# A change to a kernel

A Trainium2 kernel in Tile. Each change is traced through the code before it is run; then its result is given, and at the end why.

## The inputs

From the reference program:

~~~python
kernel_name = 'mk_conv_attn_hybrid_d4_conv_nhwc128_c1eae9'
~~~

The reference program's inputs, by name, type and shape:

~~~text
x: float32 [2, 64, 64, 128]
L0_conv_W_in: float32 [512, 128]
L0_conv_conv_w: float32 [256, 1, 3, 3]
L0_conv_conv_b: float32 [256]
L0_conv_x_proj_w: float32 [4, 40, 256]
L0_conv_dt_proj_w: float32 [4, 256, 8]
L0_conv_dt_proj_b: float32 [4, 256]
L0_conv_A_logs: float32 [1024, 16]
L0_conv_Ds: float32 [1024]
L0_conv_ln_w: float32 [256]
L0_conv_ln_b: float32 [256]
L0_conv_W_out: float32 [128, 256]
L1_conv_kernel: float32 [3, 3, 128, 128]
L1_conv_bias: float32 [128]
L1_conv_offset_w: float32 [3, 3, 128, 18]
L1_conv_offset_b: float32 [18]
L2_attn_W_in: float32 [128, 512]
L2_attn_W_delta: float32 [256, 256]
L2_attn_W_B: float32 [256, 256]
L2_attn_W_C: float32 [256, 256]
L2_attn_W_out: float32 [256, 128]
L2_attn_A: float32 [256, 256]
L2_attn_D: float32 [256]
L2_ffn_sigma: float32 [16]
L2_ffn_phi: float32 [4096, 16]
L2_ffn_M_u: float32 [4, 3, 128, 128]
L2_ffn_M_phi_plus: float32 [4, 16, 128, 128]
L2_ffn_M_phi_minus: float32 [4, 16, 128, 128]
L2_ffn_log_weights: float32 [4]
L2_ffn_gumbel: float32 [4]
L3_attn_Wq: float32 [128, 128]
L3_attn_bq: float32 [128]
L3_attn_Wk: float32 [128, 128]
L3_attn_bk: float32 [128]
L3_attn_Wv: float32 [128, 128]
L3_attn_bv: float32 [128]
L3_ffn_gate_w: float32 [64, 128]
L3_ffn_gate_b: float32 [64]
L3_ffn_weight1: float32 [64, 129, 512]
L3_ffn_weight2: float32 [64, 513, 128]
~~~

## The kernel

This version passes the check below. Parts that the changes do not touch are left out, as marked.

~~~python
from contextlib import ExitStack
import numpy as np
import concourse.bass as bass
import concourse.tile as tile
from concourse import mybir
from concourse.masks import make_identity
F32 = mybir.dt.float32
I32 = mybir.dt.int32
BF16 = mybir.dt.bfloat16
AF = mybir.ActivationFunctionType
ALU = mybir.AluOpType
AX = mybir.AxisListType
PSUM = bass.MemoryType.PSUM
DRAM = bass.MemoryType.DRAM
P = 128
B, HH, WW, C = 2, 64, 64, 128
L = HH * WW
NT = B * L // P
NTB = L // P
N = 512
# ... lines 21 to 26 left out
TS = 67
class Ctx:
# ... lines 29 to 41 left out
        at, n = PV[name]
        return self.pv[:, at : at + n]
    def r(self, name):
        at, n = RV[name]
        return self.rv[:, at : at + n]
    def copy(self, out, in_):
        self.turn ^= 1
        if self.turn:
            self.nc.vector.tensor_copy(out, in_)
        else:
            self.nc.scalar.copy(out, in_)
def rsqrt(nc, pool, out, var, eps, shape, tag):
    v = pool.tile(shape, F32, name=f"{tag}_v", tag=f"{tag}_v")
    s = pool.tile(shape, F32, name=f"{tag}_s", tag=f"{tag}_s")
    nc.vector.tensor_scalar(v, var, eps, None, ALU.add)
    nc.scalar.activation(s, v, AF.Sqrt)
    nc.vector.reciprocal(out, s)
    nc.vector.tensor_tensor(s, out, out, ALU.mult)
    nc.vector.tensor_tensor(s, s, v, ALU.mult)
    nc.vector.tensor_scalar(s, s, -0.5, 1.5, ALU.mult, ALU.add)
    nc.vector.tensor_tensor(out, out, s, ALU.mult)
def to_channels(k, ps, out, tile_of, n):
    for g in range(0, n, 4):
# ... lines 65 to 67 left out
        k.copy(out[:, g * P : (g + 4) * P], pt)
def layernorm(k, pool, ps, t0, n, tag, xn=None, xt=None):
# ... lines 70 to 77 left out
    def normalised(i):
        if xn is not None:
# ... lines 80 to 82 left out
        nc.vector.tensor_scalar(o, k.X[:, t0 + i, :], mv[:, i, 0:1], rs[:, i : i + 1], ALU.subtract, ALU.mult)
        return o
    if xt is None:
        for i in range(n):
            normalised(i)
    else:
        to_channels(k, ps, xt, normalised, n)
def groupnorm(k, pool, ps, gmat, xt, tag):
# ... lines 91 to 93 left out
    for i in range(8):
        nc.vector.bn_stats(st[:, i, :], xt[:, i * N : (i + 1) * N])
# ... lines 96 to 102 left out
    nc.vector.tensor_tensor(q, q, q, ALU.mult)
    nc.vector.tensor_tensor(q, q, mv[:, 1:2], ALU.add)
# ... lines 105 to 108 left out
    nc.vector.tensor_scalar(xt, xt, mg, rs, ALU.subtract, ALU.mult)
# ... lines 110 to 114 left out
def layer0(k):
    tc, nc, ins, X = k.tc, k.nc, k.ins, k.X
    T = N
    NC = L // T
    with ExitStack() as es:
        enter = es.enter_context
        cst = enter(tc.tile_pool(name="l0c", bufs=1))
        big = enter(tc.tile_pool(name="l0b", bufs=1))
        dr = enter(tc.tile_pool(name="l0d", bufs=1, space=DRAM))
# ... lines 124 to 129 left out
        for a in (0, 32, 64):
            nc.vector.tensor_copy(sel[a : a + 16], k.ident[a : a + 16, a : a + 16].unsqueeze(2).to_broadcast([16, 16, P]))
# ... lines 132 to 136 left out
        nc.scalar.activation(an.rearrange("p a n -> p (a n)"), k.v("a_log"), AF.Exp)
        nc.vector.tensor_scalar(an, an, -1.0, None, ALU.mult)
        dd = cst.tile([P, 8, P], F32, name="dd")
        for i in range(8):
            nc.vector.tensor_scalar(dd[:, i, :], k.ident, k.v("ds")[:, i : i + 1], None, ALU.mult)
# ... lines 142 to 144 left out
        for b in range(B):
            Xb = X[:, b * NTB : (b + 1) * NTB, :]
            with ExitStack() as e2:
                pre = e2.enter_context(tc.tile_pool(name=f"l0p{b}", bufs=1))
                wk = e2.enter_context(tc.tile_pool(name=f"l0w{b}", bufs=3))
                ps = e2.enter_context(tc.tile_pool(name=f"l0ps{b}", bufs=6, space=PSUM))
                gmat = pre.tile([P, P], F32, name="gmat")
                nc.sync.dma_start(out=gmat, in_=ins["gmat"])
                w_in = pre.tile([P, 512], F32, name="w_in")
                nc.sync.dma_start(out=w_in, in_=ins["w_in0"])
                xt = pre.tile([P, L], F32, name="xt")
                to_channels(k, ps, xt, lambda i: Xb[:, i, :], NTB)
                groupnorm(k, pre, ps, gmat, xt, "gn")
                for h in range(2):
                    for q in range(8):
                        pz = ps.tile([P, N], F32, name="pz", tag="ps")
                        nc.tensor.matmul(pz, w_in[:, 256 + h * P : 256 + (h + 1) * P], xt[:, q * N : (q + 1) * N], start=True, stop=True)
# ... lines 162 to 165 left out
                for j in range(18):
                    nc.vector.tensor_scalar(dw[:, j, :], k.ident, k.v("conv_w")[:, j : j + 1], None, ALU.mult)
                for h in range(2):
                    xp = pre.tile([P, 66, 66], F32, name="xp", bufs=2)
                    zero_frame(nc, xp)
                    for q in range(8):
                        px = ps.tile([P, N], F32, name="px", tag="ps")
                        nc.tensor.matmul(px, w_in[:, h * P : (h + 1) * P], xt[:, q * N : (q + 1) * N], start=True, stop=True)
                        k.copy(xp[:, 1 + 8 * q : 9 + 8 * q, 1:65], px.rearrange("p (h w) -> p h w", w=WW))
# ... lines 175 to 180 left out
            with ExitStack() as e2:
                ch = e2.enter_context(tc.tile_pool(name=f"l0h{b}", bufs=2))
                sm = e2.enter_context(tc.tile_pool(name=f"l0s{b}", bufs=1))
                wk = e2.enter_context(tc.tile_pool(name=f"l0k{b}", bufs=3))
                bcp = e2.enter_context(tc.tile_pool(name=f"l0e{b}", bufs=2, space=DRAM))
                ps = e2.enter_context(tc.tile_pool(name=f"l0ys{b}", bufs=1, space=PSUM))
                pc_ = e2.enter_context(tc.tile_pool(name=f"l0yc{b}", bufs=1, space=PSUM))
                pa = e2.enter_context(tc.tile_pool(name=f"l0ya{b}", bufs=4, space=PSUM))
                py = e2.enter_context(tc.tile_pool(name=f"l0yp{b}", bufs=1, space=PSUM))
                stt = sm.tile([P, 16, 2], F32, name="stt")
                def prologue(kk, c, got):
                    uc = ch.tile([P, 2, T], F32, name="uc")
                    for h in range(2):
                        if kk % 2:
                            src = U[:, h, :].rearrange("p (g i w j) -> p w g j i", g=4, i=16, w=4)[:, c // 2, 2 * (c % 2) : 2 * (c % 2) + 2]
                            for g in range(2):
                                nc.scalar.copy(uc[:, h, g * 256 : (g + 1) * 256].rearrange("p (j i) -> p j i", j=16), src[:, g])
                        else:
                            src = U[:, h, (c // 2) * 1024 : (c // 2 + 1) * 1024].rearrange("p (i w j) -> p w i j", i=16, w=4)
                            for g in range(2):
                                nc.scalar.copy(uc[:, h, g * 256 : (g + 1) * 256].rearrange("p (i j) -> p i j", i=16), src[:, 2 * (c % 2) + g])
                        yield
                    px = ps.tile([P, N], F32, name="pd", tag="ps")
# ... lines 204 to 207 left out
                    nc.scalar.copy(xd, px)
# ... lines 209 to 211 left out
                    nc.scalar.copy(cs, xd[:80])
                    dt = ch.tile([P, 2, T], F32, name="dt")
                    du = ch.tile([P, 2, T], F32, name="du")
                    e = sm.tile([P, 2, T], F32, name="e")
                    u = sm.tile([P, 2, T], F32, name="u")
                    for h in range(2):
                        bias = k.v("dt_b")[:, kk * 2 + h : kk * 2 + h + 1]
                        pd = ps.tile([P, N], F32, name="pd", tag="ps")
                        nc.tensor.matmul(pd, w_dt[96:104, kk, h * P : (h + 1) * P], xd[96:104, :], start=True, stop=True)
                        yield
                        if h == 0:
                            r = sm.tile([80, T], F32, name="r")
                            nc.gpsimd.tensor_tensor(r, xd[:80], cs, ALU.subtract)
                        nc.scalar.activation(e[:, h, :], pd, AF.Abs, bias=bias)
                        nc.scalar.activation(dt[:, h, :], pd, AF.Relu, bias=bias)
                    yield
                    nc.scalar.copy(cs[32:64], r[32:64])
                    nc.scalar.copy(cs[64:80], r[64:80])
                    nc.scalar.activation(e, e, AF.Exp, scale=-1.0)
# ... lines 231 to 234 left out
                    nc.gpsimd.tensor_tensor(dt, dt, e, ALU.add)
                    nc.scalar.copy(cs[64:80], r[64:80])
                    nc.scalar.activation(e, u, AF.Ln)
                    yield
                    nc.gpsimd.tensor_scalar(u, u, -1.0, None, ALU.add)
# ... lines 240 to 242 left out
                    nc.gpsimd.tensor_tensor(dt, dt, e, ALU.add)
                    yield
                    nc.gpsimd.tensor_tensor(du, dt, uc, ALU.mult)
                    got.append((uc, bc, cs, dt, du))
                todo = [(kk, ci) for kk in (0, 2, 1, 3) for ci in range(NC)]
                at = lambda i: (todo[i][0], NC - 1 - todo[i][1] if todo[i][0] >= 2 else todo[i][1])
                ready = []
                for _ in prologue(*at(0), ready):
# ... lines 251 to 259 left out
                def add_up(kk, c, yp):
                    for h in range(2):
                        if kk % 2:
                            o = Y[:, h, :].rearrange("p (i w) -> p w i", w=WW)[:, 8 * c : 8 * (c + 1), :]
                            nc.vector.tensor_tensor(o, yp[:, h, :].rearrange("p (w i) -> p w i", w=8), o, ALU.add)
                        else:
                            o = Y[:, h, c * T : (c + 1) * T]
                            if kk == 0:
                                nc.scalar.copy(o, yp[:, h, :])
                            else:
                                nc.vector.tensor_tensor(o, yp[:, h, :], o, ALU.add)
                with tc.manual_schedule():
                    rows, pcn, last, save = spread(ready[0][1], 0), c_row(ready[0][2], 0), None, None
                    for it, (kk, ci) in enumerate(todo):
                        c = at(it)[1]
                        uc, bc, cs, dt, du = ready.pop()
                        steps = prologue(*at(it + 1), ready) if it + 1 < len(todo) else iter(())
                        s_ = slice(None, None, -1) if kk >= 2 else slice(None)
                        for n in range(16):
                            if n % 4 == 0:
                                br = rows
                            S = wk.tile([P, 2, T], F32, name="S", bufs=4)
                            nc.gpsimd.tensor_tensor(S, du, br[:, n % 4, :].unsqueeze(1).to_broadcast([P, 2, T]), ALU.mult)
                            for h in range(2):
                                dA = pa.tile([P, T], F32, name="dA")
                                nc.scalar.activation(dA, dt[:, h, :], AF.Exp, scale=an[:, kk * 2 + h, n : n + 1])
                                init = 0.0 if ci == 0 else stt[:, n, h : h + 1]
                                nc.vector.tensor_tensor_scan(S[:, h, s_], dA[:, s_], S[:, h, s_], init, ALU.mult, ALU.add)
                            if save is not None:
                                nc.scalar.copy(*save)
                                save = None
                            if ci < NC - 1:
                                save = stt[:, n, :], (S[:, :, 0] if kk >= 2 else S[:, :, T - 1])
                            if n == 0:
                                if last is not None:
# ... lines 295 to 300 left out
                            nc.vector.tensor_tensor(M, S, pcn.unsqueeze(1).to_broadcast([P, 2, T]), ALU.mult)
                            next(steps, None)
                            if n == 14:
                                for _ in steps:
# ... lines 305 to 307 left out
                            elif ready:
                                pcn = c_row(ready[0][2], 0)
                            if n % 4 == 2:
                                if n < 14:
                                    rows = spread(bc, n // 4 + 1)
                                elif ready:
                                    rows = spread(ready[0][1], 0)
# ... lines 315 to 317 left out
            with ExitStack() as e2:
                wk = e2.enter_context(tc.tile_pool(name=f"l0f{b}", bufs=2))
                ps = e2.enter_context(tc.tile_pool(name=f"l0fs{b}", bufs=6, space=PSUM))
                for q in range(8):
                    s = slice(q * N, (q + 1) * N)
                    zt = wk.tile([P, 2, N], F32, name="zt")
                    nc.sync.dma_start(out=zt, in_=zs[:, :, b * L + q * N : b * L + (q + 1) * N].rearrange("h p t -> p h t"))
# ... lines 325 to 336 left out
                    for h in range(2):
                        o = Y[:, h, s]
                        nc.vector.scalar_tensor_tensor(o, o, k.v("ln_w")[:, h : h + 1], rs, ALU.mult, ALU.mult)
                        nc.vector.scalar_tensor_tensor(o, o, k.v("ln_b")[:, h : h + 1], zt[:, h, :], ALU.add, ALU.mult)
# ... lines 341 to 345 left out
                    nc.vector.tensor_tensor(o, po.rearrange("p (a c) -> p a c", c=C), o, ALU.add)
def zero_table(k, pool, table):
    nc = k.nc
    row = B * TS * 4
    z = pool.tile([P, row], F32, name="zero")
    nc.gpsimd.memset(z, 0.0)
    flat = table.rearrange("a c -> (a c)").rearrange("(p g f) -> p g f", p=P, f=row)
    nc.gpsimd.dma_start(out=flat, in_=z.unsqueeze(1).to_broadcast([P, TS, row]))
def layer1(k, table):
    tc, nc, ins, X = k.tc, k.nc, k.ins, k.X
    with ExitStack() as es:
        enter = es.enter_context
        cst = enter(tc.tile_pool(name="l1c", bufs=1))
# ... lines 359 to 362 left out
        with ExitStack() as e2:
            pre = e2.enter_context(tc.tile_pool(name="l1p", bufs=1))
            ps = e2.enter_context(tc.tile_pool(name="l1ps", bufs=6, space=PSUM))
# ... lines 366 to 372 left out
            for b in range(B):
                xt = pre.tile([P, L], F32, name="xt1")
                to_channels(k, ps, xt, lambda i: X[:, b * NTB + i, :], NTB)
                xp = pre.tile([P, 66, 66], F32, name="xp1", bufs=2)
                zero_frame(nc, xp)
                groupnorm(k, pre, ps, gmat, xt, "gn1")
                nc.gpsimd.tensor_copy(xp[:, 1:65, 1:65], xt.rearrange("p (h w) -> p h w", w=WW))
                xk = pre.tile([P, NTB, C], F32, name="xk")
                for g in range(0, NTB, 4):
                    pt = ps.tile([P, N], F32, name="pt1", tag="ps")
                    for j in range(4):
                        nc.tensor.transpose(pt[:, j * P : (j + 1) * P], xt[:, (g + j) * P : (g + j + 1) * P], k.ident)
                    k.copy(xk[:, g : g + 4, :].rearrange("p a c -> p (a c)"), pt)
# ... lines 386 to 393 left out
                for q in range(8):
# ... lines 395 to 398 left out
                    k.copy(ot[:, q * N : (q + 1) * N], po[:18, :])
                for g in range(0, NTB, 16):
# ... lines 401 to 403 left out
                    nc.vector.tensor_tensor(
                        off[:, b * NTB + g : b * NTB + g + 16, :],
                        pt[:, : 16 * 18].rearrange("p (a o) -> p a o", o=18),
                        k.r("offset_b").unsqueeze(1).to_broadcast([P, 16, 18]),
                        ALU.add,
# ... lines 409 to 416 left out
            for a in range(2):
                nc.vector.tensor_tensor(pt, base[:, a], offs[:, a], ALU.add)
# ... lines 419 to 423 left out
                nc.vector.tensor_scalar(rest[:, a], frac[:, a], -1.0, 1.0, ALU.mult, ALU.add)
                nc.vector.tensor_scalar(cell[:, a], tf, -2.0, 64.0, ALU.max, ALU.min)
            for b in range(B):
                s = slice(b * NTB, (b + 1) * NTB)
                nc.vector.tensor_scalar(cell[:, 0, s], cell[:, 0, s], float(TS), float((b * TS + 2) * TS + 2), ALU.mult, ALU.add)
            nc.vector.tensor_tensor(tf, cell[:, 0], cell[:, 1], ALU.add)
            nc.vector.tensor_copy(idx, tf.rearrange("p t o -> p (t o)"))
            for j in range(4):
                wy = (frac if j // 2 else rest)[:, 0]
                wx = (frac if j % 2 else rest)[:, 1]
                nc.vector.tensor_tensor(wt[:, :, j], wy.rearrange("p t o -> p (t o)"), wx.rearrange("p t o -> p (t o)"), ALU.mult)
        with ExitStack() as e2:
            gp = e2.enter_context(tc.tile_pool(name="l1g", bufs=3))
            wk = e2.enter_context(tc.tile_pool(name="l1w", bufs=2))
            ps = e2.enter_context(tc.tile_pool(name="l1gs", bufs=6, space=PSUM))
            po_ = e2.enter_context(tc.tile_pool(name="l1go", bufs=2, space=PSUM))
            for t in range(NT):
# ... lines 441 to 449 left out
                nc.vector.tensor_tensor(
                    V,
                    G.rearrange("p o (q c) -> p (o q) c", c=C),
                    wt[:, t * 9 : (t + 1) * 9, :].rearrange("p o q -> p (o q)").unsqueeze(2).to_broadcast([P, 36, C]),
                    ALU.mult,
                )
                vt = wk.tile([P, 9 * P], F32, name="vt")
                for g, n in ((0, 4), (4, 4), (8, 1)):
# ... lines 458 to 461 left out
                    nc.scalar.copy(vt[:, g * P : (g + n) * P], pv[:, : n * P])
# ... lines 463 to 466 left out
                nc.vector.tensor_tensor(X[:, t, :], po, X[:, t, :], ALU.add)
def norm_tokens(k, rs, sh):
    tc, nc, X = k.tc, k.nc, k.X
    with tc.tile_pool(name="l2n", bufs=1) as pre:
# ... lines 471 to 476 left out
        nc.vector.scalar_tensor_tensor(sh, mv[:, :, 0], -1.0, rs, ALU.mult, ALU.mult)
DW = 257
def mixing_weights(k, dr, es):
# ... lines 480 to 482 left out
    cst = es.enter_context(tc.tile_pool(name="f2c", bufs=1))
    wp = es.enter_context(tc.tile_pool(name="f2w", bufs=2))
    def work():
# ... lines 486 to 490 left out
        nc.vector.tensor_tensor(y4, k.r("log_w"), k.r("gumbel"), ALU.add)
        nc.vector.tensor_reduce(one[:, 0:1], y4, AX.X, ALU.max)
        nc.vector.tensor_scalar(y4, y4, one[:, 0:1], None, ALU.subtract)
        nc.scalar.activation(y4, y4, AF.Exp)
        nc.vector.tensor_reduce(one[:, 0:1], y4, AX.X, ALU.add)
        nc.vector.reciprocal(one[:, 1:2], one[:, 0:1])
        nc.vector.tensor_scalar(y4, y4, one[:, 1:2], None, ALU.mult)
# ... lines 498 to 505 left out
        nc.vector.tensor_tensor(w4, w4, y4, ALU.add)
# ... lines 507 to 510 left out
        for i in range(2):
# ... lines 512 to 514 left out
            nc.vector.tensor_tensor(iv, iv, src, ALU.mult)
            nc.vector.tensor_tensor(iv, iv, rt, ALU.add)
            nc.vector.tensor_scalar(sg, iv, 0.5, None, ALU.mult)
            src = sg
        def segments(out, m):
            nc.vector.tensor_scalar(out[:, 3], m[:, 0], w4[:, 0:1], None, ALU.mult)
            for i in range(1, 4):
                nc.vector.scalar_tensor_tensor(out[:, 3 - i], m[:, i], w4[:, i : i + 1], out[:, 4 - i], ALU.mult, ALU.add)
        mu = cst.tile([P, 4, 3 * C], F32, name="mu")
        nc.sync.dma_start(out=mu.rearrange("d i (t e) -> d i t e", e=C), in_=ins["mu2"].rearrange("i t d e -> d i t e"))
        mus = cst.tile([P, 4, 3 * C], F32, name="mus")
        segments(mus, mu)
        nc.sync.dma_start(out=mdr.rearrange("g d e -> d g e"), in_=mus)
        for f in range(16):
            m = wp.tile([P, 4, 2, C], F32, name="m")
            nc.sync.dma_start(out=m[:, :, 0, :], in_=ins["mpp2"][:, f].rearrange("i d e -> d i e"))
            nc.sync.dma_start(out=m[:, :, 1, :], in_=ins["mpm2"][:, f].rearrange("i d e -> d i e"))
            s = wp.tile([P, 4, 2, C], F32, name="smf")
            segments(s, m)
            nc.vector.tensor_scalar(s, s, sg[:, f : f + 1], None, ALU.mult)
            w = wp.tile([P, 4, 2, C], F32, name="wf")
            nc.vector.tensor_tensor(w[:, :, 0], s[:, :, 0], s[:, :, 1], ALU.add)
            nc.vector.tensor_tensor(w[:, :, 1], s[:, :, 0], s[:, :, 1], ALU.subtract)
            nc.sync.dma_start(out=wdr[:, f].rearrange("g d e -> d g e"), in_=w.rearrange("d g l e -> d g (l e)"))
        return wdr, mdr
    return work
def layer2(k, x1, x3, rs, sh, wdr, mdr):
    tc, nc, ins = k.tc, k.nc, k.ins
    T = N
    NB = T // P
    NCH = L // T
# ... lines 546 to 563 stand in the diff
        x2 = enter(tc.tile_pool(name="l2x", bufs=1, space=DRAM)).tile([B * L, C], F32, name="x2")
        w_in = cst.tile([P, 512], F32, name="w_in2")
        nc.sync.dma_start(out=w_in, in_=ins["w_in2"])
        a_t = cst.tile([P, 2, 256], F32, name="a_t")
        w_o = cst.tile([P, 2, C], F32, name="w_o2")
# ... lines 569 to 574 stand in the diff
        ur = cst.tile([P, 2, 16, C], F32, name="ur")
        halo = cst.tile([P, 2], F32, name="halo")
        def chunk(x, b, c):
# ... lines 578 to 584 stand in the diff
            pt = ps.tile([P, N], F32, name="pt", tag="ps")
            for j in range(NB):
                i = b * NTB + c * NB + j
                o = sm.tile([P, C], F32, name="xn", bufs=2)
                nc.scalar.activation(o, xi[:, j, :], AF.Identity, bias=sh[:, i : i + 1], scale=rs[:, i : i + 1])
# ... lines 590 to 596 stand in the diff
            for h in range(2):
                px = ps.tile([P, N], F32, name="px2", tag="ps")
# ... lines 599 to 611 stand in the diff
                        nc.tensor.matmul(pw, w[:, i, h * P : (h + 1) * P], xs[:, i, :], start=i == 0, stop=i == 1)
                    yield
                    if what == 0:
                        d = sm.tile([P, N], F32, name="d", tag="s2")
                        nc.scalar.copy(d, pw)
                        nc.sync.dma_start(out=drow[h * P : (h + 1) * P, :], in_=d)
                    elif what == 1:
# ... lines 619 to 639 stand in the diff
                ze = zt.rearrange("p q (a e) -> p q a e", e=DG)
                nc.gpsimd.tensor_tensor(ze, yv[:, q2 : q2 + 2], ze, ALU.mult)
                yield
                yield
                pt = ps.tile([P, N], F32, name="pty", tag="ps")
                for q in range(2):
                    for h in range(2):
                        nc.tensor.transpose(pt[:, (2 * q + h) * P : (2 * q + h + 1) * P], zt[:, q, h * P : (h + 1) * P], k.ident)
                yield
                yt = sm.tile([P, 2, 2, P], F32, name="yt2", tag="s2")
                nc.scalar.copy(yt.rearrange("p q h t -> p (q h t)"), pt)
                yield
                po = ps.tile([P, N], F32, name="po3", tag="ps")
# ... lines 653 to 662 stand in the diff
            yield
            yield
            st = sm.tile([P, NB, 6], F32, name="stf")
            mv = sm.tile([P, NB, 2], F32, name="mvf")
            v = sm.tile([P, NB, 4], F32, name="vf")
            for i in range(NB):
                nc.vector.bn_stats(st[:, i, :], xu[:, i, :])
            for i in range(NB):
                nc.vector.bn_aggr(mv[:, i, :], st[:, i, :])
            yield
            va, r, t, m = (v[:, :, i] for i in range(4))
            nc.gpsimd.tensor_scalar(va, mv[:, :, 1], 1e-5, None, ALU.add)
            yield
            nc.scalar.activation(t, va, AF.Sqrt)
            yield
            nc.vector.reciprocal(r, t)
            nc.gpsimd.tensor_tensor(t, r, r, ALU.mult)
            nc.gpsimd.tensor_tensor(t, t, va, ALU.mult)
            nc.gpsimd.tensor_scalar(t, t, -0.5, 1.5, ALU.mult, ALU.add)
            nc.gpsimd.tensor_tensor(r, r, t, ALU.mult)
            nc.gpsimd.tensor_tensor(m, mv[:, :, 0], r, ALU.mult)
            nc.gpsimd.tensor_scalar(m, m, -1.0, None, ALU.mult)
            yield
            yield
            for i in range(NB):
                nc.scalar.activation(xu[:, i, :], xu[:, i, :], AF.Identity, bias=v[:, i, 3:4], scale=v[:, i, 1:2])
            yield
            pt = ps.tile([P, N], F32, name="ptf", tag="ps")
            for i in range(NB):
                nc.tensor.transpose(pt[:, i * P : (i + 1) * P], xu[:, i, :], k.ident)
            yield
            xc = sm.tile([P, 2 + T], F32, name="xc")
            if c == 0:
                nc.gpsimd.memset(xc[:, 0:2], 0.0)
            else:
                nc.scalar.copy(xc[:, 0:2], halo)
            nc.scalar.copy(xc[:, 2:], pt)
            nc.scalar.copy(halo, xc[:, T:])
            yield
            pr = ps.tile([P, 2, 2, C], F32, name="pr", tag="ps")
            for a in range(2):
                for i in range(NB):
                    nc.tensor.matmul(pr[64 - 64 * (i % 2) : 128 - 64 * (i % 2), a, i // 2, :], perm[:, a, :], xu[:, i, :], start=True, stop=True)
            yield
            nc.scalar.copy(ur[:, :, 2 * c : 2 * c + 2, :], pr)
            box["xc"] = xc
            yield
        def convolve(b, c, lo, hi, box):
# ... lines 711 to 717 left out
            def load_h(i):
                if i < len(hq):
                    f, o, s, n = hq[i]
                    t = fp.tile([P, 3 * P + DW], F32, name="hk")
                    row = ins["phi2"][f, o, 0:1]
                    at = t0 - (s + n - 1) * P + PAD - P
                    nc.sync.dma_start(out=t[:, : (n - 1) * P + DW], in_=bass.AP(row.tensor, row.offset + at, [[1, P], [1, (n - 1) * P + DW]]))
                    hs[i] = t
            def load_d(i):
                if near and i < len(todo):
                    f, o = todo[i]
                    t = fp.tile([P, DW], F32, name="hd")
                    row = ins["phi2"][f, o, 0:1]
                    nc.sync.dma_start(out=t, in_=bass.AP(row.tensor, row.offset + PAD - P, [[1, P], [1, DW]]))
                    ds[i] = t
            def load_m(f):
                if f < 16:
                    ms[f] = fp.tile([P, 2, C], F32, name="mw", bufs=2)
                    nc.sync.dma_start(out=ms[f], in_=wdr[seg, f].rearrange("d (l e) -> d l e", e=C))
            load_m(0)
            for i in range(2):
                load_h(i)
                load_d(i)
            yield
            yield
            if "acc" not in box:
                box["acc"] = pc.tile([P, 2, 256], F32, name="acc")
                box["first"] = True
            acc = box["acc"]
# ... lines 747 to 753 stand in the diff
                f, o, e = late
                nc.tensor.matmul(acc.rearrange("p a s -> p (a s)"), ms[f][:, o, :], e, start=box["first"], stop=False)
                box["first"] = False
            for ui, (f, o) in enumerate(todo):
                load_d(ui + 2)
                pe = pf.tile([P, 2, 256], F32, name="pef")
                mm = []
                for s, n in past:
                    for a in range(2):
                        for j in range(s, s + n):
                            mm.append((hi_, a, j, (s + n - 1 - j) * P, 256))
                    hi_ += 1
                if near:
                    for a in range(2):
                        mm += [(None, a, 2 * c, 0, 256), (None, a, 2 * c + 1, 0, 128)]
                last_h = None
                for i, (hk, a, j, at, n) in enumerate(mm):
                    if hk is not None and hk != last_h:
                        load_h(hk + 2)
                        last_h = hk
                    par, shift = (a, 0) if o == 0 else (1 - a, 1 - a)
                    h = ds[ui] if hk is None else hs[hk]
                    nc.tensor.matmul(pe[:, a, 256 - n :], ur[:, par, j, :], h[:, at + 1 - shift : at + 1 - shift + n], start=i == 0, stop=i + 1 == len(mm))
                    if i == min(3, len(mm) - 1):
                        if late is not None:
                            mix()
                            late = None
                            if o == 1:
                                load_m(f + 1)
                        yield
                        if full is not None:
                            late, full = evict(), None
                    elif i % 4 == 3 and i + 1 < len(mm):
                        yield
                if len(mm) > 4:
                    yield
                full = f, o, pe
                if ui == 1:
                    load_m(1)
            for _ in range(2):
                yield
                if late is not None:
                    mix()
                late, full = evict() if full is not None else None, None
            yield
            if late is not None:
                mix()
            yield
        def finish(b, c, box):
# ... lines 803 to 810 stand in the diff
                for i in range(3):
                    nc.tensor.matmul(acc[:, a, :], mw[:, i * C : (i + 1) * C], xc[:, 2 + a - i : 2 + a - i + 511 : 2], start=False, stop=a == 1 and i == 2)
            yield
            o = sm.tile([P, T], F32, name="of", tag="s2b")
            nc.scalar.copy(o.rearrange("p (s a) -> p a s", a=2), acc)
            yield
# ... lines 817 to 822 stand in the diff
            yield
        todo = [(b, c) for b in range(B) for c in range(NCH)]
        boxes = {i: {} for i in todo}
        rows, Ss, ready, side, back = {}, {}, {}, [], []
        def step(q):
            while q:
# ... lines 829 to 834 stand in the diff
                row = rp.tile([P, R, T], F32, name="row")
                nc.sync.dma_start(out=row, in_=ready[i][3][r * R : (r + 1) * R, :].partition_broadcast(P))
                rows[i, r] = row
        def make_inputs(r):
            i, r = divmod(r, 256 // R)
            if i < len(todo):
# ... lines 841 to 863 stand in the diff
                pass
            ready[0] = got.pop()
# ... lines 866 to 898 stand in the diff
                        busy = bool(side)
                        step(side)
                        if busy and not side and gi < 12:
                            b_, c_ = todo[i - 1]
                            box = boxes[b_, c_]
                            back += [inputs(b_, c_, box), convolve(b_, c_, 0 if b_ == 0 else 2 * c_, 2 * c_ + 2, box), finish(b_, c_, box)]
                            if b_ == 1 and c_ + 1 < NCH:
                                back.append(convolve(b_, c_ + 1, 0, 2 * c_ + 2, boxes[b_, c_ + 1]))
                        if got:
                            ready[i + 1] = got.pop()
                        if not side or (back and back[0].gi_code is convolve.__code__):
# ... lines 910 to 921 stand in the diff
                    pass
def layer3a(k):
    tc, nc, ins, X = k.tc, k.nc, k.ins, k.X
    with ExitStack() as es:
        enter = es.enter_context
        cst = enter(tc.tile_pool(name="a3c", bufs=1))
        pool = enter(tc.tile_pool(name="a3p", bufs=2))
        wk = enter(tc.tile_pool(name="a3w", bufs=4))
        ps = enter(tc.tile_pool(name="a3ps", bufs=6, space=PSUM))
        pk = enter(tc.tile_pool(name="a3pk", bufs=2, space=PSUM))
        wq = cst.tile([P, C], F32, name="wq")
        nc.sync.dma_start(out=wq, in_=ins["wq3"])
        wkv = cst.tile([P, 2, C], F32, name="wkv")
        nc.sync.dma_start(out=wkv[:, 0, :], in_=ins["wk3"])
        nc.sync.dma_start(out=wkv[:, 1, :], in_=ins["wv3"])
        for b in range(B):
            xt = pool.tile([P, L], F32, name="xt3")
            layernorm(k, pool, ps, b * NTB, NTB, "ln3", xt=xt)
            qt = pool.tile([P, L], F32, name="qt")
            for q in range(8):
                s = slice(q * N, (q + 1) * N)
                pq = ps.tile([P, N], F32, name="pq3", tag="ps")
                nc.tensor.matmul(pq, wq, xt[:, s], start=True, stop=True)
                nc.scalar.activation(qt[:, s], pq, AF.Exp, bias=k.v("bq"))
            kvp = pk.tile([P, C], F32, name="kvp")
            for i in range(NTB):
                pkv = ps.tile([P, 2, C], F32, name="pkv", tag="ps")
                flat = pkv.rearrange("p a c -> p (a c)")
                nc.tensor.matmul(flat, xt[:, i * P : (i + 1) * P], wkv.rearrange("p a c -> p (a c)"), start=True, stop=False)
                nc.tensor.matmul(flat, k.ones, k.r("bkv")[0:1, :], start=False, stop=True)
                kv = wk.tile([P, 2, C], F32, name="kv")
                nc.scalar.activation(kv[:, 0, :], pkv[:, 0, :], AF.Exp)
# ... lines 954 to 957 left out
            for g in range(0, NTB, 4):
# ... lines 959 to 962 left out
                nc.vector.tensor_tensor(o, po.rearrange("p (a c) -> p a c", c=C), o, ALU.add)
def layer3f(k, out):
    tc, nc, ins, X = k.tc, k.nc, k.ins, k.X
    NE, EG, HF = 64, 8, 512
    with ExitStack() as es:
        enter = es.enter_context
        cst = enter(tc.tile_pool(name="m3c", bufs=1))
        ps = enter(tc.tile_pool(name="m3ps", bufs=5, space=PSUM))
        pa = enter(tc.tile_pool(name="m3pa", bufs=1, space=PSUM))
# ... lines 972 to 977 left out
        wp1 = enter(tc.tile_pool(name="m3w1", bufs=2))
        with ExitStack() as e2:
            pre = e2.enter_context(tc.tile_pool(name="m3p", bufs=1))
# ... lines 981 to 986 left out
            for b in range(B):
                xt = pre.tile([P, L], F32, name=f"xt4_{b}")
                layernorm(k, pre, ps, b * NTB, NTB, "ln4", xn=xn[:, b * NTB : (b + 1) * NTB, :], xt=xt)
                xts.append(xt)
            lg = pre.tile([P, L], F32, name="lg")
            for q in range(8):
                s = slice(q * N, (q + 1) * N)
# ... lines 994 to 1002 left out
            sm = pre.tile([P, 4], F32, name="sm3")
            nc.vector.tensor_scalar(sm[:, 0:1], m8[:, 0:1], -1.0, None, ALU.mult)
            nc.scalar.activation(lg, lg, AF.Exp, bias=sm[:, 0:1], accum_out=sm[:, 1:2])
            nc.vector.reciprocal(sm[:, 2:3], sm[:, 1:2])
            nc.vector.scalar_tensor_tensor(G, lg, sm[:, 2:3], chosen, ALU.mult, ALU.mult)
            gt = pre.tile([P, NTB, P], F32, name="gt")
            to_channels(k, ps, gt.rearrange("p i e -> p (i e)"), lambda i: G[:, i * P : (i + 1) * P], NTB)
            pp = pa.tile([P, P], F32, name="pp")
# ... lines 1011 to 1014 left out
        wp2 = enter(tc.tile_pool(name="m3w2", bufs=4))
        pooled = xw.rearrange("p (b e) -> p e b", b=B)
        hid = cst.tile([P, NE, 4, B], F32, name="hid")
        phid = pa.tile([P, NE, 4, B], F32, name="phid")
# ... lines 1019 to 1024 left out
        nc.vector.tensor_tensor(hid, phid, b1.unsqueeze(3).to_broadcast([P, NE, 4, B]), ALU.add)
        nc.scalar.activation(hid, hid, AF.Gelu)
        pout = pa.tile([P, B, NE], F32, name="pout")
# ... lines 1028 to 1035 left out
        nc.vector.tensor_tensor(oc, pout, b2.unsqueeze(1).to_broadcast([P, B, NE]), ALU.add)
# ... lines 1037 to 1043 left out
        for b in range(B):
            for g in range(0, NTB, 4):
# ... lines 1046 to 1048 left out
                s = slice(b * NTB + g, b * NTB + g + 4)
                nc.vector.tensor_tensor(X[:, s, :], py.rearrange("p (a c) -> p a c", c=C), X[:, s, :], ALU.add)
# ... lines 1051 to 1057 left out
def kernel_body(tc, ins, out, stages=STAGES):
    nc = tc.nc
    with ExitStack() as es:
        pool = es.enter_context(tc.tile_pool(name="top", bufs=1))
        dr = es.enter_context(tc.tile_pool(name="topd", bufs=1, space=DRAM))
# ... lines 1063 to 1068 left out
        if two or "0" in stages or "1" in stages:
            with tc.tile_pool(name="x01", bufs=1) as xp:
                k.X = xp.tile([P, NT, C], F32, name="X")
                move(nc, k.X, tokens(x))
                if "1" in stages:
                    table = dr.tile([B * TS * TS, 4 * C], F32, name="table")
                    with tc.tile_pool(name="zt", bufs=1) as zp:
                        zero_table(k, zp, table)
# ... lines 1077 to 1087 left out
                x = dr.tile([B * L, C], F32, name="x1")
# ... lines 1089 to 1093 left out
        with tc.tile_pool(name="x3", bufs=1) as xp:
# ... lines 1095 to 1102 left out
def laid_out(i):
# ... lines 1104 to 1126 left out
    assert all(pv[n].shape[1] == w for n, (_, w) in PV.items())
# ... lines 1128 to 1130 left out
    rows = np.asarray(i["L0_conv_x_proj_w"]).transpose(2, 0, 1)
    for at in (0, 32, 64):
        xp[:, :, at : at + 16] = rows[:, :, 24:40]
    xp[:, :, 96:104] = rows[:, :, 0:8]
    xp[:, :, 112:128] = rows[:, :, 8:24]
# ... lines 1136 to 1173 left out
def kernel(**inputs):
# ... lines 1175 to 1178 left out
    for name, a in laid_out(inputs).items():
        arrays[f"in_{name}_dram"] = a
        ins[name] = nc.dram_tensor(f"in_{name}_dram", a.shape, mybir.dt.from_np(a.dtype), kind="ExternalInput").ap()
# ... lines 1182 to 1186 left out
~~~

## The check

Each version is built for the chip and then run in the instruction-level simulator with its race detector on. The run must end, and the outputs must be finite and agree with the reference within bounds. A version can fail by a data race, a semaphore race, a deadlock, NaN or inf, wrong values, a read of memory that it has not written, or a refusal by the build. The simulator fills memory that was never written with NaN and refuses most reads of bytes that still belong to an earlier tile. Tile gives a tile its slot at its first write; tiles of one tag take their slots in the order in which the code first writes them, while other ready work may be reordered; a deadlock over slots is found when the kernel is built.

## Change 1, to the kernel above

~~~diff
--- before.py
+++ after.py
@@ -546,18 +546,20 @@
     DG = 8
     NG = 256 // DG
     R = 4
+    NDA = 3
     with ExitStack() as es:
         enter = es.enter_context
         cst = enter(tc.tile_pool(name="l2c", bufs=1))
+        xtp = enter(tc.tile_pool(name="l2t", bufs=1))
         gc = enter(tc.tile_pool(name="l2g", bufs=2))
         sm = enter(tc.tile_pool(name="l2s", bufs=1))
         rp = enter(tc.tile_pool(name="l2r", bufs=3))
         sp = enter(tc.tile_pool(name="l2h", bufs=3))
-        zp = enter(tc.tile_pool(name="l2z", bufs=2))
+        zp = enter(tc.tile_pool(name="l2z", bufs=1))
         fp = enter(tc.tile_pool(name="l2f", bufs=3))
         ddr = enter(tc.tile_pool(name="l2d", bufs=2, space=DRAM))
-        pa = enter(tc.tile_pool(name="l2pa", bufs=3, space=PSUM))
-        pz_ = enter(tc.tile_pool(name="l2pz", bufs=1, space=PSUM))
+        pa = enter(tc.tile_pool(name="l2pa", bufs=1, space=PSUM))
+        pz_ = enter(tc.tile_pool(name="l2pz", bufs=2, space=PSUM))
         ps = enter(tc.tile_pool(name="l2ps", bufs=1, space=PSUM))
         pf = enter(tc.tile_pool(name="l2pf", bufs=2, space=PSUM))
         pc = enter(tc.tile_pool(name="l2pc", bufs=1, space=PSUM))
@@ -569,6 +571,9 @@
         for dst, src in ((a_t, "a2"), (w_o, "w_out2")):
             nc.sync.dma_start(out=dst, in_=ins[src].rearrange("(a p) c -> p a c", p=P))
         state = cst.tile([P, 2, 256], F32, name="state")
+        dAs = [(pa if i == 0 else cst).tile([P, 2, T], F32, name=f"dA{i}") for i in range(NDA)]
+        for t in dAs:
+            nc.vector.memset(t[:, :, 0:1], 0.0)
         perm = cst.tile([P, 2, 64], F32, name="perm")
         for a in range(2):
             nc.vector.tensor_copy(perm[:, a, :], k.ident[:, a::2][:, ::-1])
@@ -578,7 +583,7 @@
             t0 = b * L + c * T
             return x[t0 : t0 + T, :].rearrange("(i p) c -> p i c", p=P)
         def prologue(b, c, got):
-            xi = sm.tile([P, NB, C], F32, name="xi", tag="x1")
+            xi = sm.tile([P, NB, C], F32, name="xi", tag="s2")
             nc.sync.dma_start(out=xi, in_=chunk(x1, b, c))
             yield
             yield
@@ -590,7 +595,7 @@
                 nc.tensor.transpose(pt[:, j * P : (j + 1) * P], o, k.ident)
                 if j % 2:
                     yield
-            xt = gc.tile([P, T], F32, name="xt2")
+            xt = xtp.tile([P, T], F32, name="xt2")
             nc.scalar.copy(xt, pt)
             yield
             xs = sm.tile([P, 2, N], F32, name="xs", tag="s4")
@@ -599,13 +604,23 @@
                 nc.tensor.matmul(px, w_in[:, h * P : (h + 1) * P], xt, start=True, stop=True)
                 yield
                 nc.scalar.copy(xs[:, h, :], px)
+            ea = cst.tile([P, 2, 256], F32, name="ea")
             g = gc.tile([P, 2, T], F32, name="g")
             cv = gc.tile([P, 2, T], F32, name="cv")
             drow = ddr.tile([256, T], F32, name="drow")
             for w_, what in (("w_delta2", 0), ("w_b2", 1), ("w_c2", 2)):
-                w = cst.tile([P, 2, 256], F32, name="w", bufs=2)
+                w = cst.tile([P, 2, 256], F32, name="w")
                 nc.sync.dma_start(out=w, in_=ins[w_].rearrange("(a p) c -> p a c", p=P))
                 yield
+                yield
+                if what == 0:
+                    pd = ps.tile([P, N], F32, name="pd0", tag="ps")
+                    for i in range(2):
+                        nc.tensor.matmul(pd[:, :256], xs[:, i, 0:1].to_broadcast([P, P]), w[:, i, :], start=i == 0, stop=i == 1)
+                    yield
+                    nc.vector.tensor_tensor(ea, a_t, pd[:, :256].unsqueeze(1).to_broadcast([P, 2, 256]), ALU.mult)
+                    yield
+                    nc.scalar.activation(ea, ea, AF.Exp)
                 for h in range(2):
                     pw = ps.tile([P, N], F32, name="pw2", tag="ps")
                     for i in range(2):
@@ -619,21 +634,19 @@
                         nc.vector.tensor_tensor(g[:, h, :], pw, xs[:, h, :], ALU.mult)
                     else:
                         nc.scalar.copy(cv[:, h, :], pw)
-            got.append((xt, g, cv, drow))
+            got.append((xt, g, cv, drow, ea))
         def epilogue(b, c, xt, zd):
             y = sm.tile([P, NG * NB, DG], F32, name="y2", tag="s4")
             for j in range(4):
                 src = bass.AP(zd.tensor, zd.offset + 32 * j * 32 * DG, [[33 * DG, 32], [P * 32 * DG, NG * NB], [1, DG]])
                 nc.sync.dma_start(out=y[32 * j : 32 * j + 32], in_=src)
-            xo = sm.tile([P, NB, C], F32, name="xo", tag="x1")
-            nc.sync.dma_start(out=xo, in_=chunk(x1, b, c))
             yv = y.rearrange("p (a q) e -> p q a e", q=NB)
             for q2 in range(0, NB, 2):
                 pg = ps.tile([P, 2, 256], F32, name="pg", tag="ps")
                 for q in range(2):
                     nc.tensor.matmul(pg[:, q, :], xt[:, (q2 + q) * P : (q2 + q + 1) * P], w_in[:, 256:512], start=True, stop=True)
                 yield
-                zt = sm.tile([P, 2, 256], F32, name="zt2")
+                zt = sm.tile([P, 2, 256], F32, name="zt2", tag="s2")
                 nc.scalar.activation(zt, pg, AF.Silu)
                 yield
                 yield
@@ -653,10 +666,13 @@
                 for q in range(2):
                     for h in range(2):
                         nc.tensor.matmul(po[:, q * P : (q + 1) * P], yt[:, q, h, :], w_o[:, h, :], start=h == 0, stop=h == 1)
-                yield
-                o = xo[:, q2 : q2 + 2, :]
+                o = sm.tile([P, 2, C], F32, name="xo", tag="s2")
+                nc.sync.dma_start(out=o, in_=chunk(x1, b, c)[:, q2 : q2 + 2, :])
+                yield
+                yield
+                yield
                 nc.vector.tensor_tensor(o, po[:, : 2 * P].rearrange("p (a c) -> p a c", c=C), o, ALU.add)
-            nc.sync.dma_start(out=chunk(x2, b, c), in_=xo)
+                nc.sync.dma_start(out=chunk(x2, b, c)[:, q2 : q2 + 2, :], in_=o)
         def inputs(b, c, box):
             xu = sm.tile([P, NB, C], F32, name="xu", tag="s2b")
             nc.sync.dma_start(out=xu, in_=chunk(x2, b, c))
@@ -747,7 +763,7 @@
             hi_, full, late = 0, None, None
             def evict():
                 f, o, pe = full
-                e = fp.tile([P, N], F32, name="e", bufs=1)
+                e = fp.tile([P, N], F32, name="e", bufs=2)
                 nc.scalar.copy(e, pe.rearrange("p a s -> p (a s)"))
                 return f, o, e
             def mix():
@@ -803,8 +819,6 @@
             acc, xc = box["acc"], box["xc"]
             mw = sm.tile([P, 3 * C], F32, name="mw3", tag="s2b")
             nc.sync.dma_start(out=mw, in_=mdr[{0: 0, 1: 1, 2: 2, 3: 2}.get(c, 3)])
-            xo = sm.tile([P, NB, C], F32, name="xf")
-            nc.sync.dma_start(out=xo, in_=chunk(x2, b, c))
             yield
             yield
             for a in range(2):
@@ -817,6 +831,11 @@
             pt = ps.tile([P, N], F32, name="pto", tag="ps")
             for i in range(NB):
                 nc.tensor.transpose(pt[:, i * P : (i + 1) * P], o[:, i * P : (i + 1) * P], k.ident)
+            yield
+            xo = sm.tile([P, NB, C], F32, name="xf", tag="s2b")
+            nc.sync.dma_start(out=xo, in_=chunk(x2, b, c))
+            yield
+            yield
             yield
             nc.vector.tensor_tensor(xo, pt.rearrange("p (a c) -> p a c", c=C), xo, ALU.add)
             nc.sync.dma_start(out=chunk(x3, b, c), in_=xo)
@@ -829,6 +848,8 @@
                 if next(q[0], q) is not q:
                     return
                 q.pop(0)
+        def advance(q):
+            q[:] = [gen for gen in q if next(gen, q) is not q]
         def load_row(r):
             i, r = divmod(r, 256 // R)
             if i < len(todo):
@@ -841,23 +862,30 @@
                 gi, q = divmod(r * R, DG)
                 if q == 0:
                     Ss[i, gi] = sp.tile([P, 2, DG, T], F32, name="S")
-                for h in range(2):
-                    nc.gpsimd.tensor_tensor(Ss[i, gi][:, h, q : q + R, :], rows[i, r], ready[i][1][:, h, :].unsqueeze(1).to_broadcast([P, R, T]), ALU.mult)
+                row, g = rows[i, r], ready[i][1]
+                nc.gpsimd.tensor_tensor(Ss[i, gi][:, :, q : q + R, :], row.unsqueeze(1).to_broadcast([P, 2, R, T]), g.unsqueeze(2).to_broadcast([P, 2, R, T]), ALU.mult)
         def contract(i, gi, zd):
             S, cv = Ss.pop((i, gi)), ready[i][2]
+            ev = None
             for q2 in range(0, NB, 2):
                 Z = pz_.tile([P, 2, DG, 32], F32, name="Z")
                 for q in range(2):
+                    yield
+                    if ev is not None:
+                        evict_z(*ev)
+                        ev = None
+                    yield
                     for h in range(2):
                         for j in range(4):
                             s = slice((q2 + q) * P + 32 * j, (q2 + q) * P + 32 * j + 32)
                             nc.tensor.matmul(Z[32 * j : 32 * j + 32, q], cv[:, h, s], S[:, h, :, s], start=h == 0, stop=h == 1)
-                    yield
-                yield
-                ze = zp.tile([P, 2, 32, DG], F32, name="ze")
-                nc.scalar.copy(ze.rearrange("p q t e -> p q e t"), Z)
-                nc.sync.dma_start(out=zd[gi, q2 : q2 + 2].rearrange("q p t e -> p q (t e)"), in_=ze.rearrange("p q t e -> p q (t e)"))
-                yield
+                ev = gi, q2, Z, zd
+            yield
+            evict_z(*ev)
+        def evict_z(gi, q2, Z, zd):
+            ze = zp.tile([P, 2, 32, DG], F32, name="ze")
+            nc.scalar.copy(ze.rearrange("p q t e -> p q e t"), Z)
+            nc.sync.dma_start(out=zd[gi, q2 : q2 + 2].rearrange("q p t e -> p q (t e)"), in_=ze.rearrange("p q t e -> p q (t e)"))
         with tc.manual_schedule():
             got = []
             for _ in prologue(*todo[0], got):
@@ -866,33 +894,37 @@
             for r in range(2):
                 load_row(r)
             make_inputs(0)
-            zq, save = [], None
+            zq, save, nda = [], None, 0
             for i, (b, c) in enumerate(todo):
-                xt, g, cv, drow = ready[i]
+                xt, g, cv, drow, ea = ready[i]
                 zd = ddr.tile([NG, NB, P, 32, DG], F32, name="zd")
                 if i + 1 < len(todo):
                     pro = prologue(*todo[i + 1], got)
                 for gi in range(NG):
+                    S = Ss[i, gi]
                     for j in range(DG):
                         d = gi * DG + j
                         r = i * (256 // R) + d // R
                         if d % R == 0:
                             load_row(r + 2)
                             make_inputs(r + 1)
-                        S = Ss[i, gi]
-                        row = rows[i, d // R]
-                        for h in range(2):
-                            dA = pa.tile([P, T], F32, name="dA2")
-                            nc.scalar.activation(dA, row[:, j % R, :], AF.Exp, scale=a_t[:, h, d : d + 1])
-                            s = S[:, h, j, :]
-                            nc.vector.tensor_tensor_scan(s, dA, s, 0.0 if c == 0 else state[:, h, d : d + 1], ALU.mult, ALU.add)
-                        if j == 0 and save is not None:
+                            if c > 0:
+                                if d in (0, 256 - 2 * DG):
+                                    m = slice(0, 256 - 2 * DG) if d == 0 else slice(256 - 2 * DG, 256)
+                                    nc.vector.tensor_tensor(state[:, :, m], state[:, :, m], ea[:, :, m], ALU.mult)
+                                nc.vector.tensor_tensor(S[:, :, j : j + R, 0], S[:, :, j : j + R, 0], state[:, :, d : d + R], ALU.add)
+                        h, d2, j2 = j % 2, d - j % 2, j - j % 2
+                        dA = dAs[nda % NDA]
+                        nda += 1
+                        for e in range(2):
+                            nc.scalar.activation(dA[:, e, 1:], rows[i, d2 // R][:, (d2 + e) % R, 1:], AF.Exp, scale=a_t[:, h, d2 + e : d2 + e + 1])
+                        s = S[:, h, j2 : j2 + 2, :].rearrange("p e t -> p (e t)")
+                        nc.vector.tensor_tensor_scan(s, dA.rearrange("p e t -> p (e t)"), s, 0.0, ALU.mult, ALU.add)
+                        if j == 2 and save is not None:
                             nc.scalar.copy(*save)
                             save = None
-                        step(zq)
-                        if gi == 0 and j == 7 and i > 0:
-                            while zq:
-                                step(zq)
+                        advance(zq)
+                        if gi == 1 and j == 3 and i > 0:
                             side.append(epilogue(*todo[i - 1], ready.pop(i - 1)[0], zd_))
                         if gi == 12 and j == 0 and i + 1 < len(todo):
                             side.append(pro)
@@ -910,12 +942,10 @@
                             step(back)
                     if c < NCH - 1:
                         save = state[:, :, gi * DG : (gi + 1) * DG], S[:, :, :, T - 1]
-                    while zq:
-                        step(zq)
                     zq.append(contract(i, gi, zd))
                 zd_ = zd
             while zq:
-                step(zq)
+                advance(zq)
             last = todo[-1]
             for gen in (epilogue(*last, ready[len(todo) - 1][0], zd_), *back, inputs(*last, boxes[last]), convolve(*last, 2 * NCH - 2, 2 * NCH, boxes[last]), finish(*last, boxes[last])):
                 for _ in gen:
~~~

### Trace

1. Hunks in order.
- Pools: new `xtp` (bufs=1); `zp` goes 2→1, `pa` 3→1, `pz_` 1→2; `NDA = 3`.
- `dAs`: one [P,2,512] tile in PSUM and two in `cst`, with column 0 of each half set to zero.
- `prologue`: `xi` moves to tag `s2`, `xt2` moves from `gc` (bufs=2) to `xtp`, `ea` is new in `cst`, `w` goes 2→1, and `pd0` is new in tag `ps`.
- `epilogue`: `zt2` and `xo` share `s2`, with the x1 load and x2 store done per pair.
- `evict`: `e` goes 1→2. `finish`: `xf` moves to `s2b` and is loaded later.
- `advance` is new. `make_inputs` issues one four-dim multiply. `contract` defers its eviction.
- Main loop: paired scans of 1024 elements, the state folded in through `ea`, the save at j==2, the epilogue queued at gi 1 j 3.

2. PSUM space. `pa` holds one 4 KiB tile, 2 banks. `Z` is 2·8·32 = 512 fp32, one bank, twice: 2. `ps` takes 1, `pf` 2, `pc` 1. The sum is 8 banks of 8. In SBUF, the two `dA` tiles add 8 KiB, `ea` 2 and `e` 2. `w`, `xt2`, `ze`, the `x1` tag, `zt2` and `xf` give back 2 each, 12 in all. Net growth is zero, so space closes.

3. Do the paired scans keep rows apart? `dA[:, e, 0]` is zeroed once, and the activations write only `dA[:, e, 1:]`, so zeros stay at flat positions 0 and 512. At 512 the scan computes 0·previous + S, which restarts row d2+1. With j=0,1 the pair is d2=0, h=0 then h=1; with j=6,7 it is rows 6,7. Each row is scanned once per h. The operands are VectorE reads of PSUM and SBUF with an SBUF output, and ScalarE writes PSUM as fp32; both are legal under the Trainium skill's page on PSUM. The scan has one PSUM tensor, which also fits that page.

4. Does the carried state enter correctly? `pd0` gives sum_k xs[k,0]·w[k,d] on every partition, because its stationary operand is column 0 broadcast. That is the delta row at t=0, matching `rows` at column 0. `ea = exp(a_t·delta0)`, and `state·ea` added to S column 0 equals the first step of the old scan. Saves: group gi is saved at j==2 of gi+1. At d=0 of the next chunk groups 0..30 are saved and only 31 is pending; the multiply covers 0:240 (groups 0..29). At d=240 it covers 240:256, after group 31 was saved at gi 0 j 2. The arithmetic closes.

5. Slots next, `xt2` first. `xtp` has bufs=1. `prologue` writes `xt = xtp.tile(...)` with `nc.scalar.copy(xt, pt)`. Who reads it last? Besides the two `px2` matmuls, `epilogue(*todo[i - 1], ready.pop(i - 1)[0], zd_)` passes this tile in, where `pg` is computed with `xt[:, (q2 + q) * P : ...]` as an operand. So `xt` of chunk i lives until the epilogue of chunk i.

6. Trips by hand. Before the loop, `prologue(*todo[0])` writes xt(0) into the only slot. At i=0, gi=12, j=0, `side.append(pro)` queues the prologue of chunk 1. The line following is `busy = bool(side)` with `step(side)`, once for every j. The yields before the `xt` copy are two after the `xi` load and two in the transpose loop (j=1 and 3), so the copy is traced on the fifth call: gi=12, j=4. Epilogue(0) is queued only at i=1, gi=1, j=3. The first write of xt(1) is therefore traced more than 150 rows before the last reads of xt(0).

7. Question: could another order save it? xt(1) may be written only after xt(0) is released, which needs the four pairs' worth of `pg` matmuls of epilogue(0), two per q2. Those need a slot of tag `ps` in the pool with bufs=1. That slot is held by `pt` of prologue(1), whose reader is `nc.scalar.copy(xt, pt)`, the very instruction that waits. `pt` is first written before `pg` in code order, and tiles of one tag take slots in that order.
   Correction to the count: q2 runs over 0 and 2, so there are two `pg` tiles and four matmuls. The cycle is unchanged: copy into xt(1) → release of xt(0) → `pg` → the `ps` slot → release of `pt` → copy into xt(1). Reordering unrelated work does not break it, and `tc.manual_schedule()` gives no reason to expect more freedom.
   In the code before, `gc` had two slots for `xt2`: xt(1) took the second, and xt(2), written at i=1 gi=12, came after epilogue(0), queued near the start of i=1. That removed second slot is what held this together.

8. `ea` has the same shape of lifetime. It sits in `cst` with bufs=1. In chunk i=1 (c=1), `ea` of that chunk is read at d=240, gi=30. Prologue(2) writes the new `ea` after ten yields (2+2+1+2, then 2, then 1), on the eleventh call, at gi=13, j=2. Both instructions are on VectorE, the write traced first and the slot's last reader later. In program order this is a second cycle, though it comes after the first. i=0 escapes it, since c=0 never reads `ea`.

9. Remaining places, briefly. `Z` with two slots: the eviction of one pair is traced during the next pair's first trip, before the slot is needed a third time. The last eviction of group gi comes after nine advances counting the final one, while the next group's contract is queued after 8 rows; `advance` runs both in list order, so the old one evicts first. `S` has three slots, with at most groups gi−1, gi and gi+1 alive. Epilogue `s2` tiles rotate through one slot: `zt2` is read by the transposes before `yt2` is written, `yt2` by the matmuls before `xo`. `xi` takes `s2` after epilogue work is finished, and its readers precede `d`. In `finish`, `of` is read by the transposes before `xf` loads if `xf` shares its slot. These close.

10. Weighing. The arithmetic and the bank count hold. The single `xt2` slot makes a cycle with the single `ps` slot already in the first chunk, on every schedule, and `ea` adds another in the second chunk. A cycle over slots is found while the kernel is built, ahead of any simulated value or race. The forecast is a deadlock.

Verdict before the run: it deadlocks (chance of passing: 4 in 100).

### Result

The version deadlocked.

~~~text
DeadlockException: Deadlock detected!
Tile xt2_27777 (needed by I-27778, InstTensorCopy from kernel.py::599) is waiting for a slot of tag 'xt2' (without tag= or offset=, a tile's tag is its name) of pool 'l2t' (bufs=1); all of that tag's slots are held by xt2_26839.
If the tiles on a line above must be live at the same time, raise bufs= for their tag or give some of them another tag.
  line 1213, in kernel: with tile.TileContext(nc) as tc:
~~~

## Trying a fix

Steps 5 to 7 found it: xt2_27777 is chunk 1's, xt2_26839 chunk 0's, in the one slot of l2t. Step 8's `ea` cycle needs mending too. A DRAM copy of `xt`, reloaded through `s2`, and an earlier second state multiply end both lifetimes without new SBUF.

~~~diff
--- before.py
+++ after.py
@@ -598,4 +598,6 @@
             xt = xtp.tile([P, T], F32, name="xt2")
             nc.scalar.copy(xt, pt)
+            xtd = ddr.tile([P, T], F32, name="xtd")
+            nc.sync.dma_start(out=xtd, in_=xt)
             yield
             xs = sm.tile([P, 2, N], F32, name="xs", tag="s4")
@@ -635,5 +637,5 @@
                     else:
                         nc.scalar.copy(cv[:, h, :], pw)
-            got.append((xt, g, cv, drow, ea))
+            got.append((xtd, g, cv, drow, ea))
         def epilogue(b, c, xt, zd):
             y = sm.tile([P, NG * NB, DG], F32, name="y2", tag="s4")
@@ -643,7 +645,9 @@
             yv = y.rearrange("p (a q) e -> p q a e", q=NB)
             for q2 in range(0, NB, 2):
+                xq = sm.tile([P, 2 * P], F32, name="xq", tag="s2")
+                nc.sync.dma_start(out=xq, in_=xt[:, q2 * P : (q2 + 2) * P])
                 pg = ps.tile([P, 2, 256], F32, name="pg", tag="ps")
                 for q in range(2):
-                    nc.tensor.matmul(pg[:, q, :], xt[:, (q2 + q) * P : (q2 + q + 1) * P], w_in[:, 256:512], start=True, stop=True)
+                    nc.tensor.matmul(pg[:, q, :], xq[:, q * P : (q + 1) * P], w_in[:, 256:512], start=True, stop=True)
                 yield
                 zt = sm.tile([P, 2, 256], F32, name="zt2", tag="s2")
@@ -910,5 +914,5 @@
                             make_inputs(r + 1)
                             if c > 0:
-                                if d in (0, 256 - 2 * DG):
+                                if d in (0, DG):
                                     m = slice(0, 256 - 2 * DG) if d == 0 else slice(256 - 2 * DG, 256)
                                     nc.vector.tensor_tensor(state[:, :, m], state[:, :, m], ea[:, :, m], ALU.mult)
~~~

`xt2` now ends with the prologue's matmuls and store; `xtd` in DRAM covers the wait for the epilogue. `xq` is read before `zt2` takes `s2`. At d=8 group 31 is already saved, so every `ea` read precedes the next prologue's write at gi=13. SBUF and PSUM totals and yield counts stay unchanged. The main risk left is a slot order elsewhere that the first deadlock hid. Chance of passing: 80 in 100.

The patched version passed the check.

The run confirms the patched build and its simulated results; it does not prove any hunk alone, and the patched version was not run on a chip. The patch cures the fault, since no SBUF tile of `xt` waits for the epilogue. It gives up keeping `xt` on chip between prologue and epilogue, for one store and two reloads per chunk, and the late second state multiply. Giving `xt2` and `ea` two slots each would need 4 KiB more, which this kernel's SBUF does not have left.

## Why change 1 failed

The rule is that of a slot: with bufs=1 the next chunk's `xt2` can be written only when the last readers of the current one are done, and these include matmuls of a generator queued in the next chunk. In the code, the first write comes 167 rows before the first of those reads and 177 rows before the last.

In the kernel before the change the same copy had two slots in `gc`, and `epilogue` was queued at gi == 0, j == 7 of the next chunk, ahead of the third `xt2`.

On a chip. The build stops while the instructions are being ordered, so no program exists and nothing reaches a chip.

The trace in hindsight. The forecast was right, and steps 5 to 7 decided it.

Step 9 has two false counts. "nine advances counting the final one" should be ten: `contract` has 8 yields in its loops and one before the last `evict_z`. "at most groups gi−1, gi and gi+1" misses gi−2, whose last matmuls run at j=0 of gi; three slots still suffice, because gi+1 is first written at j=4.

Step 7's path through the `ps` slot is consistent with the code, but the message names only `xt2`. Its remark on `tc.manual_schedule()` was a guess.

Step 8's second fault, `ea`, recounts correctly from the code, but no run showed it alone. The patched version removes it: the second multiply moves to d == DG, gi=1, after group 31 is saved at gi=0, j=2.

To carry over. When a tile's pool is cut from two slots to one in a software-pipelined loop, compare where the next iteration's first write is issued with where this iteration's last read is issued, including readers queued in a later generator.
